# A change to a kernel

A Trainium2 kernel in raw Bass. Each change is traced through the code before it is run; then its result is given, and at the end why.

## The inputs

From the reference program:

~~~python
kernel_name = 'mk_cond_seq_d4_seqx_r4_7df1fe'
~~~

The reference program's inputs, by name, type and shape:

~~~text
x: float32 [4, 512, 512]
itok_B_17_1546: int32 [4]
itok_B_1_2: int32 [4]
_lenS: int32 [4]
L0_cond_Wq: float32 [512, 512]
L0_cond_Wk: float32 [512, 512]
L0_cond_Wv: float32 [512, 512]
L0_cond_Wp: float32 [512, 512]
L0_cond_bp: float32 [512]
L0_cond_cW1: float32 [512, 2048]
L0_cond_cb1: float32 [2048]
L0_cond_cW2: float32 [2048, 512]
L0_cond_cb2: float32 [512]
L0_cond_mW1: float32 [1024, 2048]
L0_cond_mb1: float32 [2048]
L0_cond_mW2: float32 [2048, 512]
L0_cond_mb2: float32 [512]
L1_cond_W_down: float32 [3, 512, 256]
L1_cond_b_down: float32 [3, 256]
L1_cond_W_up: float32 [3, 256, 512]
L1_cond_b_up: float32 [3, 512]
L1_cond_gamma: float32 [3, 512]
L1_cond_beta: float32 [3, 512]
L2_cond_Wq: float32 [512, 512]
L2_cond_Wk: float32 [512, 512]
L2_cond_Wv: float32 [512, 512]
L2_cond_Wp: float32 [512, 512]
L2_cond_bp: float32 [512]
L2_cond_cW1: float32 [512, 2048]
L2_cond_cb1: float32 [2048]
L2_cond_cW2: float32 [2048, 512]
L2_cond_cb2: float32 [512]
L2_cond_mW1: float32 [1024, 2048]
L2_cond_mb1: float32 [2048]
L2_cond_mW2: float32 [2048, 512]
L2_cond_mb2: float32 [512]
L3_cond_W_down: float32 [3, 512, 256]
L3_cond_b_down: float32 [3, 256]
L3_cond_W_up: float32 [3, 256, 512]
L3_cond_b_up: float32 [3, 512]
L3_cond_ln_w: float32 [3, 512]
L3_cond_ln_b: float32 [3, 512]
~~~

## The kernel

This version passes the check below. Parts that the changes do not touch are left out, as marked.

~~~python
from contextlib import ExitStack
import numpy as np
import concourse.bass as bass
from concourse import mybir
F32, F32R, I32 = mybir.dt.float32, mybir.dt.float32r, mybir.dt.int32
ACT, ALU, AX = mybir.ActivationFunctionType, mybir.AluOpType, mybir.AxisListType
P = 128
D = 512
T = 512
KT = D // P
HID = 2048
HC = 256
MC = HC // P
CH = HID // HC
BATCHES, GROUP, LAYERS, ROLES = 4, 2, 2, 3
ROUNDS = LAYERS * BATCHES // GROUP
EPS = 1e-5
SCALE = float(D) ** -0.5
PIECE = 1024
BLK = 256
STAGE_BLOCKS = 7
A11, A12, S1, S2, A22, S3, S4 = range(7)
UP_AT = {A11: 0, A12: 1, S1: 2, S2: 3, S3: 4, A22: 5, S4: 6}
DOWN_AT = {A11: 0, S1: 1, S2: 2, A12: 3, S3: 4, A22: 5, S4: 6}
PARTS = {"A": ((0, 4), (4, 3)), "C": ((0, 4), (4, 3)), "D": ((0, 3), (3, 4))}
# ... lines 26 to 29 left out
FOLDS = 2 * LAYERS
N_FOLD = 4 * FOLDS
SLOTS = 2 * CH
LASTS = (CH - 1, SLOTS - 1)
M_Y0, M_V0, M_S0, M_Y1, M_V1, M_T0, M_S1 = range(0, 28, KT)
M_O0, M_T1, M_O1 = (28, 29, 34, 35), 30, (36, 37, 38, 39)
M_ATT = 40
S_Y0, S_V0, S_Y1, S_V1, S_P0, S_P1 = range(0, 24, KT)
S_ATT = 24
Q1, Q5, Q6, Q2, Q7, Q4, Q3 = range(7)
PRODUCTS = 7
WEIGHT = {Q1: A11, Q2: A12, Q5: S1, Q6: S2, Q4: A22, Q7: S3, Q3: S4}
# ... lines 42 to 50 left out
RING_GROUP = {("A", 0): 0, ("C", 0): 4, ("A", 1): 8, ("C", 1): 11, ("D", 0): 11, ("D", 1): 14}
RING_D = 14
RING = 18
def ring_of(part):
    at = {}
    for q, block in WEIGHT.items():
        pos = (DOWN_AT if part == "D" else UP_AT)[block]
        for group, (first, n) in enumerate(PARTS[part]):
            if first <= pos < first + n:
                at[q] = RING_GROUP[part, group] + pos - first
    return at
RING_A, RING_C, RING_DQ = ring_of("A"), ring_of("C"), ring_of("D")
# ... lines 63 to 77 left out
ATT_BUILDS = 10
ATT_T = {T1: 1, T3: 2, T2: 3, T4: 4}
# ... lines 80 to 85 left out
def seven(n):
    return CH <= n < SLOTS - 1
def amid(n):
    return CH < n < SLOTS - 1
def counts(per_slot):
    before, total = [], 0
    for n in range(SLOTS):
        before.append(total)
        total += per_slot(n)
    return before, total
# ... lines 96 to 100 left out
ROUND_HSUMS = len(HID_SUMS) * (SLOTS - 1 - CH)
# ... lines 102 to 104 left out
def weight_stream():
    ops, pieces = [], []
    def plain(r, name, at):
        pieces.append(((r, name), at))
        ops.append((r, name))
    def staged_up(r, n):
        pieces.append(((r, "A", n), n % 2 if n < CH else 0))
        if n >= CH:
            pieces.append(((r, "C", n), 1))
    def up(r, n, group):
        if group == 0:
            staged_up(r, n)
        for part in "A" if n < CH else "AC":
            ops.append((r, part, n, group))
    def down(r, n):
        pieces.append(((r, "D", n), 2))
        ops.append((r, "D", n))
    def seven_down(r, n, group):
        if group == 0:
            pieces.append(((r, "D", n), 2))
        ops.append((r, "D", n, group))
# ... lines 126 to 128 left out
    for r in range(ROUNDS):
# ... lines 130 to 141 left out
        for n in range(CH + 1, SLOTS):
            seven_down(r, n - 1, 0)
            ops.append((r, "A", n, 1))
            seven_down(r, n - 1, 1)
            ops.append((r, "C", n, 1))
            if n + 1 < SLOTS:
                up(r, n + 1, 0)
        adapter_down(r)
        down(r, SLOTS - 1)
# ... lines 151 to 157 left out
W_AT = {key: N_FOLD + n + 1 for n, key in enumerate(OPS)}
# ... lines 159 to 161 left out
    LAST_OP[op_key[:3]] = W_AT[op_key]
STAGE_NTH, STAGE_FREE = {}, {}
stage_held, stage_loads = [[], [], []], [0, 0, 0]
for piece_key, stage_at in PIECES:
    stage_loads[stage_at] += 1
# ... lines 167 to 186 stand in the diff
        cursor = [1152]
        def place(name, shape, dt=F32, at=None):
            size = 4
            for n in shape[1:]:
                size *= n
            if at is None:
                at = cursor[0]
                cursor[0] = (at + size + 31) // 32 * 32
            return nc.alloc_sbuf_tensor_at(name, shape, dt, offset=at)
        def sem(name):
            return ctx.enter_context(nc.semaphore(name))
# ... lines 198 to 209 left out
        stage = [place(f"stage{n}", [P, STAGE_BLOCKS, BLK]) for n in range(3)]
        fold_staging = place("fold_staging", [P, 4, PIECE], F32, at=stage_at)
        xs = place("xs", [P, GROUP, KT, T])
        ring = place("ring", [P, 2, RING * BLK], F32R)
# ... lines 214 to 216 left out
        vec = place("vec", [P, LAYERS, NVEC])
        avec = place("avec", [P, LAYERS * BATCHES, NAVEC])
        cbias = place("cbias", [P, LAYERS * BATCHES, KT])
# ... lines 220 to 227 left out
        nmax = place("nmax", [P, GROUP * KT])
        rsum = place("rsum", [P, GROUP * KT])
        rinv = place("rinv", [P, GROUP * KT])
        bank = [ctx.enter_context(nc.psum_tensor(f"bank{i}", [P, 512], F32)) for i in range(4)]
        pair = [ctx.enter_context(nc.psum_tensor(f"bank{i}{i + 1}", [P, 2, 512], F32)) for i in (4, 6)]
# ... lines 233 to 239 stand in the diff
        x_in, x_early, x_res, x_kept = (sem(n) for n in ("x_in", "x_early", "x_res", "x_kept"))
        small_in, role_in, avec_in = sem("small_in"), sem("role_in"), sem("avec_in")
        const_ready, iota_ready, code_ready, hot_ready, cbias_ready = (
            sem(n) for n in ("const_ready", "iota_ready", "code_ready", "hot_ready", "cbias_ready"))
        att_done, at_hi, at_lo = sem("att_done"), sem("at_hi"), sem("at_lo")
        smax_done, nmax_ready, exp_done, rinv_done, p_ready = (
            sem(n) for n in ("smax_done", "nmax_ready", "exp_done", "rinv_done", "p_ready"))
        x_hi, x_lo = sem("x_hi"), sem("x_lo")
        attn_f, attn_t, attn_hi, attn_lo = (sem(n) for n in ("attn_f", "attn_t", "attn_hi", "attn_lo"))
        cms_t, cms_hi, cms_lo = (sem(n) for n in ("cms_t", "cms_hi", "cms_lo"))
        prod_done, down_done, snapped, combined, gelu_done, h_hi, h_lo, added = (
            sem(n) for n in ("prod_done", "down_done", "snapped", "combined", "gelu_done", "h_hi", "h_lo", "added"))
        hid_sum = sem("hid_sum")
        res_added = [sem(f"res_added{b}") for b in range(GROUP)]
        z_ready, z_hi, z_lo = (sem(n) for n in ("z_ready", "z_hi", "z_lo"))
        ada_done, ada_raw, ada_hi, ada_lo, ada_added = (
            sem(n) for n in ("ada_done", "ada_raw", "ada_hi", "ada_lo", "ada_added"))
        sum_step, ls_hi_ready, ls_lo_ready, stat_done, centred, squared, std_ready, rstd_ready, scaled, x_final = (
            sem(n) for n in ("sum_step", "ls_hi_ready", "ls_lo_ready", "stat_done", "centred", "squared",
                             "std_ready", "rstd_ready", "scaled", "x_final"))
        out_done = sem("out_done")
# ... lines 261 to 274 left out
        def block_hi(t, block, j=0, n=2):
            return t[:, HI_AT[block] + j:HI_AT[block] + j + n, :]
        def block_lo(t, block, j=0, n=2):
            return t[:, LO_AT[block] + j:LO_AT[block] + j + n, :]
# ... lines 279 to 288 left out
        def staged(key):
            first, n = PARTS[key[1]][key[3]] if len(key) == 4 else (0, 4)
            return stage[STAGE_OF[key[:3]]][:, first:first + n, :]
        def ring_part(key, h):
            if len(key) == 4:
                at, n = RING_GROUP[key[1], key[3]], PARTS[key[1]][key[3]][1]
            else:
                at, n = RING_D if key[1] == "D" else PLAIN_RING[key[1]], 4
# ... lines 297 to 308 stand in the diff
            return r * ROUND_DOWNS + DOWN_BEFORE[n] + DOWN_ORDER[n + 1 in LASTS].index(q) + 1
        def added_at(r, n, b, m):
            return seven_down_at(r, n, LAST_DRAIN[b, m // 2 * 2]) if seven(n) else plain_down_at(r, n, b, m)
        def down_at(r, n, b):
            return plain_down_at(r, n, b, KT - 1)
        def down_end(r, n):
            return r * ROUND_DOWNS + DOWN_BEFORE[n] + (PRODUCTS if seven(n) else GROUP * KT)
        def prod_at(r, n, q):
            return r * ROUND_PRODUCTS + PROD_BEFORE[n] + UP_ORDER[amid(n)].index(q) + 1
        def plain_at(r, tile):
            return r * ROUND_PRODUCTS + PLAIN_DONE[tile]
        def prod8_at(r, part, q):
            return r * ROUND_PRODUCTS + PROD_BEFORE[CH] + PRODUCTS * part + ORDER8[part].index(q) + 1
# ... lines 322 to 327 left out
        def hidden_at(r, n, tile):
            return r * ROUND_HIDDEN + HID_BEFORE[n] + split_order(n).index(tile) + 1
        def operand_at(r, n, blk):
            return r * ROUND_HIDDEN + HID_BEFORE[n] + HID_SPLIT.index(blk) + 1
# ... lines 332 to 335 left out
        def hsum_at(r, n, blk):
            return r * ROUND_HSUMS + len(HID_SUMS) * (n - CH) + HID_SUMS.index(blk) + 1
        def gelu_at(r, n, tile):
            order = (0, 1, 2, 3) if n == 0 else (0, 2, 3, 1) if amid(n) or n == CH else (0, 3, 1, 2)
            return (r * SLOTS + n) * 4 + order.index(tile) + 1
        block = ctx.enter_context(nc.Block())
        @block.sync
        def _(sp):
            def load(key, src):
# ... lines 345 to 356 stand in the diff
                    sp.wait_ge(fold_out[w], layer * 16 + 16)
# ... lines 358 to 370 stand in the diff
                role = sp.value_load(role_sb[0:1, (r % 2) * GROUP + b:(r % 2) * GROUP + b + 1], min_val=0, max_val=ROLES - 1)
                src = ada_w[bass.ds(((r // 2) * ROLES + role) * 2 + q, 1), :, :].rearrange("a p n -> (a p) n")
                load((r, "du"[q] + str(b)), src)
            def keep_x(r):
                to = x_mid[r] if r < 2 else out[r - 2]
                done = x_kept if r < 2 else out_done
                for n in range(GROUP * KT):
                    sp.wait_ge(x_final, r * GROUP * KT + n + 1)
                    sp.dma_start(to[:, n // KT, n % KT, :], xs[:, n // KT, n % KT, :]).then_inc(done, 16)
            for q in range(N_FOLD):
                if q >= 4:
                    sp.wait_ge(w_lo, q - 3)
                sp.dma_start(fold_staging[:, q % 4, :], fold_w[q - q % 4 + FOLD_ORDER[q % 4]]).then_inc(fold_in[q % 4], 16)
            sp.wait_ge(role_in, 16)
# ... lines 385 to 391 stand in the diff
                    if r - 1 < 2:
                        sp.wait_ge(x_kept, 16 * GROUP * KT * r)
                    else:
# ... lines 395 to 400 stand in the diff
                        load_ada(r, 0, 0)
                        load_ada(r, 1, 0)
                    if n >= CH:
                        load_down(r, n)
                    if CH <= n + 1 < SLOTS:
                        load_up(r, n + 1, "C")
# ... lines 407 to 410 left out
                if r + 1 < ROUNDS:
                    sp.wait_ge(prod_done, prod_at(r, SLOTS - 1, Q3))
                    sp.dma_start(pc[:, :, :, :], x_t[1] if r == 0 else x_mid[r - 1]).then_inc(x_early, 16)
                    load_attend(r + 1)
            keep_x(ROUNDS - 1)
            sp.wait_ge(out_done, 16 * 2 * GROUP * KT)
        @block.gpsimd
        def _(pool):
            pool.memset(ident[:, :], 0.0).then_inc(iota_ready, 1)
            pool.memset(mean_f[:, :], 1.0 / D)
# ... lines 421 to 426 left out
            pool.dma_start(vec[:, :, :], vecs).then_inc(small_in, 16)
            pool.dma_start(code_i[:, :], codes.to_broadcast((P, BATCHES))).then_inc(small_in, 16)
            pool.wait_ge(role_in, 16)
            for n in range(BATCHES):
                role = pool.value_load(role_sb[0:1, n:n + 1], min_val=0, max_val=ROLES - 1)
# ... lines 432 to 453 stand in the diff
                    pool.wait_ge(h_lo, operand_at(r, n, B11))
                    pool.tensor_tensor(raw[:, 0, :], raw[:, 0, :], raw[:, 2, :], ALU.subtract).then_inc(hid_sum, 1)
                elif blk == T3:
                    pool.wait_ge(gelu_done, gelu_at(r, n, 3))
                    pool.wait_ge(hid_sum, hsum_at(r, n, T1))
                    pool.tensor_tensor(raw[:, 2, :], raw[:, 3, :], raw[:, 2, :], ALU.subtract).then_inc(hid_sum, 1)
                elif blk == T2:
                    pool.wait_ge(h_lo, operand_at(r, n, B22))
                    pool.wait_ge(hid_sum, hsum_at(r, n, T3))
                    pool.tensor_tensor(raw[:, 3, :], raw[:, 0, :], raw[:, 3, :], ALU.add).then_inc(hid_sum, 1)
# ... lines 464 to 467 left out
            def residual(r, b):
                if b == 0:
                    if r == 0:
                        pool.wait_ge(x_in, 16)
                    else:
# ... lines 473 to 482 stand in the diff
                residual(r, 0)
                for n in range(CH, SLOTS):
                    if n > CH:
                        hidden_sum(r, n - 1, T4)
                    else:
                        residual(r, 1)
                    sum_ahead(r, n)
                    if n < SLOTS - 1:
# ... lines 491 to 498 stand in the diff
                last = len(parts) - 1
                for n, (lh, ll, rh, rl) in enumerate(parts):
                    if ready:
                        ready(n)
                    pe.matmul(dst, lh, rh, start=start and n == 0, stop=False, skip_group_check=not start)
                    pe.matmul(dst, lh, rl, start=False, stop=False, skip_group_check=not start)
                    done = pe.matmul(dst, ll, rh, start=False, stop=n == last, skip_group_check=not start)
                if done_sem is not None:
                    done.then_inc(done_sem, 1)
            def plain_w(name, lo, hi):
                at = PLAIN_RING[name] * BLK
                return ring[:, 0, at + lo:at + hi], ring[:, 1, at + lo:at + hi]
            def fold(f):
# ... lines 512 to 514 left out
                for m in range(KT):
# ... lines 516 to 518 left out
                    for k in range(KT):
                        lh, ll = operand(0, k)
                        parts.append((lh[:, m * P:(m + 1) * P], ll[:, m * P:(m + 1) * P], *operand(1, k)))
                    tile(bank[4 * (f % 2) + m][:, :], parts, fold_done,
                         (lambda k: pe.wait_ge(w_lo, 4 * f + 2 + k // 2 * 2)) if m == 0 else None)
            def project_y(b, m, dst):
                tile(dst, [(*plain_w(f"A{k // 2}", (k % 2) * D + m * P, (k % 2) * D + (m + 1) * P),
                            half_hi(xa, b, k), half_lo(xa, b, k)) for k in range(KT)], att_done)
            def project_v(b, m, dst):
                tile(dst, [(half_hi(xa, b, k)[:, m * P:(m + 1) * P], half_lo(xa, b, k)[:, m * P:(m + 1) * P],
                            *plain_w(f"U{k // 2}", (k % 2) * D, (k % 2 + 1) * D)) for k in range(KT)], att_done)
# ... lines 530 to 547 left out
            def attend(r):
                before = r - 1
# ... lines 550 to 552 left out
                for m in range(KT):
                    if r == 0:
                        pe.wait_ge(fold_raw, 8 + m + 1)
                    else:
                        pe.wait_ge(ada_added, before * GROUP * KT + KT + m + 1)
                    project_y(0, m, bank[m][:, :])
                if r:
                    norm_stat(before, 0, (4, 5))
                pe.wait_ge(w_lo, W_AT[r, "U1"])
                for m in range(KT):
                    if r == 0:
                        pe.wait_ge(fold_raw, 12 + KT)
                    elif m >= 2:
                        pe.wait_ge(centred, before * GROUP * KT + (m - 1) * KT)
# ... lines 567 to 570 left out
                if r:
                    pe.wait_ge(at_lo, s0 + S_V0 + 2)
                    norm_stat(before, 1, (6, 7))
                pe.wait_ge(x_lo, 4 * r + 4)
                pe.wait_ge(at_lo, s0 + S_V0 + KT)
                for m in range(KT):
                    if r and m >= 2:
                        pe.wait_ge(std_ready, before * GROUP + (m - 1))
# ... lines 579 to 601 left out
            def operand(src, blocks, q):
                return [(ring[:, 0, blocks[q] * BLK + j * P:blocks[q] * BLK + (j + 1) * P],
                         ring[:, 1, blocks[q] * BLK + j * P:blocks[q] * BLK + (j + 1) * P],
                         src[:, HI_AT[OPERAND[q]] + j, :], src[:, LO_AT[OPERAND[q]] + j, :]) for j in range(2)]
            def product(r, n, q):
# ... lines 607 to 609 left out
                def operand_ready(k):
                    if n == 1 and k == 0:
                        pe.wait_ge(attn_lo, r * ATT_BUILDS + ATT_BUILT[OPERAND[q]])
                    if n > CH and k == 2 and q in (Q1, Q7 if n in LASTS else Q3):
                        pe.wait_ge(w_lo, W_AT[r, "C", n, int(q != Q1)])
                tile(bank[BANK[q]][:, :], parts, prod_done, operand_ready, start=q in FRESH)
            def up_plain(r):
                def weights(m, k):
                    at = PLAIN_RING["P"] * BLK + (2 * k + m) * P
# ... lines 619 to 621 left out
                for m in range(2):
                    tile(bank[m][:, :], [(*weights(m, 2 * half + j), xa[:, HI_AT[blk] + j, :], xa[:, LO_AT[blk] + j, :])
                                         for half, blk in enumerate((B11, B21)) for j in range(2)], prod_done)
# ... lines 625 to 631 left out
            def up_parted(r):
                n = CH
                pe.wait_ge(w_lo, W_AT[r, "A", n, 1])
# ... lines 635 to 643 left out
                pe.wait_ge(w_lo, W_AT[r, "C", n, 1])
# ... lines 645 to 647 left out
            def up(r, n, q):
                if q == Q1:
                    pe.wait_ge(w_lo, W_AT[r, "A", n, 0])
                    if n == 1:
                        pe.wait_ge(gelu_done, gelu_at(r, 0, 0))
                    elif n == CH + 1:
# ... lines 654 to 656 left out
                elif q == Q5:
                    if n == 1:
                        pe.wait_ge(gelu_done, gelu_at(r, 0, 1))
                    elif n == CH + 1:
# ... lines 661 to 663 left out
                elif q == Q6:
                    pe.wait_ge(snapped, snap_at_(r, n, COPY_P1))
                elif q in (Q7, Q3):
                    pe.wait_ge(w_lo, W_AT[r, "A", n, 1])
                    pe.wait_ge(snapped, snap_at_(r, n, COPY_U2))
                elif q == Q4:
                    pe.wait_ge(combined, comb_at(r, n, C22))
                product(r, n, q)
            def down_product(r, n, q):
                pe.wait_ge(w_lo, W_AT[r, "D", n, int(q not in (Q1, Q5, Q6))])
                pe.wait_ge(h_lo, operand_at(r, n, OPERAND[q]))
                before = {Q6: Q1, Q7: Q6, Q4: Q7, Q3: Q5, Q2: Q3}
                if q in before:
                    pe.wait_ge(added, seven_down_at(r, n, before[q]))
                elif n > CH:
# ... lines 679 to 682 left out
                two, at, tiles = pair[int(q in (Q5, Q3, Q2))], RING_DQ[q] * BLK, HID_AT[OPERAND[q]]
# ... lines 684 to 687 left out
            def down(r, n, b):
                if b == 0:
                    pe.wait_ge(w_lo, W_AT[r, "D", n])
# ... lines 691 to 693 left out
                for m in range(KT):
                    if b:
                        pe.wait_ge(added, plain_down_at(r, n, 0, m))
                    elif n == SLOTS - 1:
                        pe.wait_ge(added, seven_down_at(r, n - 1, Q4 if m < 2 else Q2))
                    elif n:
                        pe.wait_ge(added, plain_down_at(r, n - 1, 1, m))
                    tile(bank[4 + m][:, :],
                         [(ring[:, 0, (RING_D * BLK + k * D + m * P):(RING_D * BLK + k * D + (m + 1) * P)],
                           ring[:, 1, (RING_D * BLK + k * D + m * P):(RING_D * BLK + k * D + (m + 1) * P)],
# ... lines 704 to 714 left out
            def mlp(r):
                for n in range(SLOTS):
                    if n == 0:
                        up_plain(r)
                    elif n == CH:
                        up_parted(r)
                    elif n < CH:
# ... lines 722 to 733 left out
                    elif n < SLOTS - 1:
# ... lines 735 to 753 left out
            def adapt(r, between=None):
# ... lines 755 to 761 left out
                for b in range(GROUP):
                    pe.wait_ge(w_lo, W_AT[r, f"u{b}"])
                    pe.wait_ge(ada_lo, r * GROUP * MC + MC * (b + 1))
                    for m in range(KT):
                        if b == 0:
                            pe.wait_ge(added, added_at(r, SLOTS - 1, 1, m))
                        tile(bank[(4 if b == 0 else 0) + m][:, :],
                             [(*plain_w(f"u{b}", k * D + m * P, k * D + (m + 1) * P),
# ... lines 770 to 800 left out
        def _(act):
            def split_hi(key):
                piece = key[:3]
                act.wait_ge(stage_in[STAGE_OF[piece]], 16 * STAGE_NTH[piece])
                act.activation(ring_part(key, 0), staged(key), ACT.Copy).then_inc(w_hi, 1)
            def up_hi(r, n, group):
                for part in "A" if n < CH else "AC":
                    split_hi((r, part, n, group))
# ... lines 809 to 827 left out
            def attend(r):
                before, m0, layer, t0 = r - 1, r * M_ATT, r // 2, r * len(ATT_T)
                if r:
                    act.wait_ge(ada_done, before * 12 + 12)
                    split_hi((r, "U1"))
                    norm_sums(before, 0)
                plain_hi(m0 + M_Y0, lambda m: bank[m][:, :], yp_hi)
                x_split(r, 1)
                if r:
                    norm_squares(before)
                    norm_sums(before, 1)
                plain_hi(m0 + M_V0, lambda m: bank[V0_BANKS[m]][:, :], lambda m: half_hi(vc, 0, m))
                exps(r, 0, bank[0:4])
                if r:
                    norm_std(before, (6, 7))
# ... lines 843 to 848 left out
                def attn(b, m):
                    act.wait_ge(att_done, m0 + (M_O0, M_O1)[b][m] + 1)
                    act.activation(pc[:, b, m, :], bank[4 + m][:, :], ACT.Identity,
                                   bias=vec[:, layer, BP + m:BP + m + 1]).then_inc(attn_f, 1)
# ... lines 853 to 889 left out
            def slot8(r):
# ... lines 891 to 893 left out
                split_hi((r, "A", n + 1, 0))
# ... lines 895 to 898 left out
                split_hi((r, "C", n + 1, 0))
# ... lines 900 to 923 left out
            def take(r, n, q, to):
                act.wait_ge(prod_done, prod_at(r, n, q))
                act.activation(to, bank[BANK[q]][:, :], ACT.Copy).then_inc(snapped, 1)
# ... lines 927 to 940 left out
            def sum_hi(r, n, blk):
# ... lines 942 to 944 left out
                elif seven(n - 1):
# ... lines 946 to 948 left out
            def seven_slot(r, n):
                last = n in LASTS
                split_hi((r, "D", n - 1, 0))
                split_hi((r, "A", n, 1))
                act.wait_ge(down_done, down_end(r, n - 2))
                if n == CH + 1:
# ... lines 955 to 961 left out
                    split_hi((r, "D", n - 1, 1))
                else:
                    split_hi((r, "D", n - 1, 1))
# ... lines 965 to 972 left out
                split_hi((r, "C", n, 1))
# ... lines 974 to 977 left out
                if last:
# ... lines 979 to 985 left out
                    split_hi((r, "D", n))
                else:
                    operand_b_hi(r, n, B11)
                    split_hi((r, "A", n + 1, 0))
                    act.wait_ge(combined, comb_at(r, n, C12))
                    gelu(r, n, 2, raw[:, 2, :])
                    split_hi((r, "C", n + 1, 0))
# ... lines 993 to 999 left out
                if last:
# ... lines 1001 to 1006 left out
            def slot(r, n):
                first, last = n == 0, n in LASTS
                if not first:
# ... lines 1010 to 1014 left out
                if not first:
                    split_hi((r, "D", n - 1))
# ... lines 1017 to 1025 left out
                if not first:
                    act.wait_ge(down_done, down_at(r, n - 1, 0))
                hidden_hi(r, n, 0)
                if last:
                    act.wait_ge(down_done, down_at(r, n - 1, 1))
                    hidden_hi(r, n, 3)
                    split_hi((r, "D", n))
# ... lines 1033 to 1037 left out
                if last:
# ... lines 1039 to 1041 left out
            def adapt(r):
# ... lines 1043 to 1047 left out
                act.wait_ge(down_done, down_at(r, SLOTS - 1, 1))
# ... lines 1049 to 1066 left out
            def norm_squares(r):
                for n in range(GROUP * KT):
# ... lines 1069 to 1071 left out
                    elif n >= KT:
# ... lines 1073 to 1078 left out
            def fold_hi(f):
                if f >= 2:
                    act.wait_ge(fold_done, KT * (f - 1))
                for n, q in enumerate(FOLD_ORDER):
                    act.wait_ge(fold_in[n], 16 * (f + 1))
                    act.activation(fold_piece(f, q)[0], fold_stage(n), ACT.Copy).then_inc(w_hi, 1)
            def fold_copy(f):
                if f >= 2:
                    act.wait_ge(fold_out[f % 2], 16)
                for m in range(KT):
                    act.wait_ge(fold_done, KT * f + m + 1)
                    act.activation(pc[:, f % 2, m, :], bank[4 * (f % 2) + m][:, :], ACT.Copy).then_inc(fold_raw, 1)
# ... lines 1091 to 1115 stand in the diff
            fold_copy(0)
            fold_hi(2)
            fold_copy(1)
            fold_hi(3)
            act.wait_ge(x_in, 16)
            x_split(0, 0)
# ... lines 1122 to 1129 stand in the diff
            act.wait_ge(small_in, 32)
            act.wait_ge(avec_in, 16 * LAYERS * BATCHES)
            for r in range(ROUNDS):
# ... lines 1133 to 1140 stand in the diff
                    elif n < CH:
                        slot(r, n)
                    else:
                        seven_slot(r, n)
                adapt(r)
            last = (ROUNDS - 1) * GROUP * KT
            for b in range(GROUP):
                for k in range(KT):
                    act.wait_ge(centred, last + KT * b + k + 1)
                    act.activation(pc[:, b, k, :], xs[:, b, k, :], ACT.Square).then_inc(squared, 1)
                norm_std(ROUNDS - 1, (6, 7), (2, 4), (b,))
            for n in range(GROUP * KT):
                act.wait_ge(scaled, last + n + 1)
# ... lines 1154 to 1157 left out
        @block.vector
        def _(dve):
            def split_lo(key):
                dve.wait_ge(w_hi, W_AT[key])
                dve.tensor_tensor(ring_part(key, 1), staged(key), f32(ring_part(key, 0)), ALU.subtract).then_inc(w_lo, 1)
            def up_lo(r, n, group):
                for part in "A" if n < CH else "AC":
                    split_lo((r, part, n, group))
# ... lines 1166 to 1187 left out
            def x_split(r, b):
                src = xs if r == 0 else pc
                for h, k in enumerate(range(0, KT, 2)):
# ... lines 1191 to 1199 left out
            def attend(r):
                before, m0, s0, t0, f0 = r - 1, r * M_ATT, r * S_ATT, r * ATT_BUILDS, r * GROUP * KT
                step0 = r * len(ATT_T)
                if r:
                    norm_sums(before)
# ... lines 1205 to 1207 left out
                if r:
                    norm_centre(before, 0)
                    norm_centre(before, 1)
                    norm_square_sums(before)
# ... lines 1212 to 1214 left out
                if r:
                    norm_rstd(before, 0)
                split_lo((r, "P"))
                plain_lo(s0 + S_V1, lambda m: bank[m][:, :], lambda m: half_hi(vc, 1, m), lambda m: half_lo(vc, 1, m))
                if r:
                    norm_scale(before, 0)
                plain_lo(s0 + S_P0, lambda m: bank[4 + m][:, :], lambda m: ph_hi[:, m, :], lambda m: ph_lo[:, m, :])
                if r:
                    norm_rstd(before, 1)
                    norm_affine(before, 0)
                softmax(r, 1, m0 + M_S1, bank[0:4])
                if r:
                    norm_scale(before, 1)
                    norm_affine(before, 1)
# ... lines 1229 to 1257 left out
            def slot8(r):
                n = CH
                def combine8(q, to, other):
                    dve.wait_ge(prod_done, prod8_at(r, 1, q))
                    dve.tensor_tensor(to, bank[BANK8[q]][:, :], other, ALU.add).then_inc(combined, 1)
# ... lines 1263 to 1265 left out
                split_lo((r, "A", n + 1, 0))
# ... lines 1267 to 1271 left out
                split_lo((r, "C", n + 1, 0))
# ... lines 1273 to 1277 left out
            def seven_add(r, n, q):
# ... lines 1279 to 1283 left out
                elif n > CH:
# ... lines 1285 to 1288 left out
                if n == CH and q in FIRST_DRAIN:
                    for j in range(2):
                        bias = vec[:, r // 2, MB2 + m + j:MB2 + m + j + 1]
                        if minus:
                            done = dve.scalar_tensor_tensor(acc[:, j, :], acc[:, j, :], bias, src[:, j, :], ALU.add, ALU.subtract)
                        else:
                            done = dve.scalar_tensor_tensor(acc[:, j, :], src[:, j, :], bias, acc[:, j, :], ALU.add, ALU.add)
                elif minus:
                    done = dve.tensor_tensor(acc, acc, src[:, :, :], ALU.subtract)
                else:
                    done = dve.tensor_tensor(acc, src[:, :, :], acc, ALU.add)
                done.then_inc(added, 1)
            def down_add(r, n, b, m):
                dve.wait_ge(down_done, plain_down_at(r, n, b, m))
                src = bank[4 + m][:, :]
                if n == 0:
                    row = 2 * r + b
                    dve.wait_ge(attn_lo, (r + 1) * ATT_BUILDS)
                    done = dve.tensor_scalar(pc[:, b, m, :], src, cbias[:, row, m:m + 1], None, ALU.add)
                else:
                    acc = (pc if n < CH else xs)[:, b, m, :]
                    dve.wait_ge(added, added_at(r, n - 1, b, m))
                    done = dve.tensor_tensor(acc, src, acc, ALU.add)
                done.then_inc(added, 1)
            def combine(r, n, which):
                q, to = (Q7, 3) if which == C22 else (Q3, 2)
                dve.wait_ge(snapped, snap_at_(r, n, COPY_P5))
                dve.wait_ge(prod_done, prod_at(r, n, q))
                dve.wait_ge(h_lo, raw_free(r, n, to))
                if to == 3 and seven(n - 1):
                    dve.wait_ge(hid_sum, hsum_at(r, n - 1, T4))
                dve.tensor_tensor(raw[:, to, :], bank[BANK[q]][:, :], snap[:, 0, :], ALU.add).then_inc(combined, 1)
# ... lines 1321 to 1332 left out
            def seven_slot(r, n):
                last = n in LASTS
                split_lo((r, "D", n - 1, 0))
                if n > CH + 1:
                    seven_add(r, n - 2, Q2)
                split_lo((r, "A", n, 1))
                if n > CH + 1:
                    split_lo((r, "D", n - 1, 1))
# ... lines 1341 to 1344 left out
                else:
# ... lines 1346 to 1351 left out
                    split_lo((r, "D", n - 1, 1))
# ... lines 1353 to 1355 left out
                split_lo((r, "C", n, 1))
                seven_add(r, n - 1, Q3)
                if last:
# ... lines 1359 to 1366 left out
                    split_lo((r, "D", n))
# ... lines 1368 to 1371 left out
                else:
                    hidden_lo(r, n, B11)
                    split_lo((r, "A", n + 1, 0))
# ... lines 1375 to 1377 left out
                    split_lo((r, "C", n + 1, 0))
# ... lines 1379 to 1381 left out
            def slot(r, n):
                first, last = n == 0, n in LASTS
                hidden_lo(r, n - 1, 2)
                hidden_lo(r, n - 1, 3)
                split_lo((r, "D", n - 1))
# ... lines 1387 to 1392 left out
                if last:
# ... lines 1394 to 1396 left out
                    split_lo((r, "D", n))
# ... lines 1398 to 1405 left out
                if not last:
# ... lines 1407 to 1446 left out
            def adapt(r, more):
# ... lines 1448 to 1455 left out
                for b in range(GROUP):
                    for k in range(KT):
                        dve.wait_ge(ada_done, r * 12 + 4 + KT * b + k + 1)
                        dve.scalar_tensor_tensor(xs[:, b, k, :], bank[(4 if b == 0 else 0) + k][:, :],
                                                 avec[:, 2 * r + b, BU + k:BU + k + 1], xs[:, b, k, :],
                                                 ALU.add, ALU.add).then_inc(ada_added, 1)
# ... lines 1462 to 1465 left out
            def norm_sum3(r, what, b, terms, ready):
                at = r * 12 + 6 * what + 3 * b
                for n in range(3):
# ... lines 1469 to 1472 left out
                    dve.tensor_tensor(lsum[:, b, :], lsum[:, b, :] if n else terms(0), terms(n + 1),
                                      ALU.add).then_inc(sum_step, 1)
# ... lines 1475 to 1483 left out
            def norm_centre(r, b, at=None):
                dve.wait_ge(stat_done, r * 4 + (b + 1 if at is None else at))
# ... lines 1486 to 1499 left out
            def norm_affine(r, b):
                row = 2 * r + b
                for k in range(KT):
                    dve.wait_ge(scaled, r * GROUP * KT + KT * b + k + 1)
                    dve.tensor_scalar(xs[:, b, k, :], xs[:, b, k, :], avec[:, row, GA + k:GA + k + 1],
                                      avec[:, row, BE + k:BE + k + 1], ALU.mult, ALU.add).then_inc(x_final, 1)
# ... lines 1506 to 1524 left out
            for layer in range(LAYERS):
                for n in range(BATCHES):
                    dve.tensor_tensor(cbias[:, BATCHES * layer + n, :], hot[:, n, :], vec[:, layer, CB2:CB2 + KT],
                                      ALU.add).then_inc(cbias_ready, 1)
            dve.wait_ge(avec_in, 16 * LAYERS * BATCHES)
            dve.wait_ge(cbias_ready, LAYERS * BATCHES)
# ... lines 1531 to 1555 left out
def kernel(**inputs):
# ... lines 1557 to 1562 left out
    fold_w, cms_w, mod_w, vecs = [], [], [], []
# ... lines 1564 to 1591 left out
~~~

## The check

Each version is built for the chip and then run in the instruction-level simulator with its race detector on. The run must end, and the outputs must be finite and agree with the reference within bounds. A version can fail by a data race, a semaphore race, a deadlock, NaN or inf, wrong values, a read of memory that it has not written, or a refusal by the build. The simulator fills memory that was never written with NaN and refuses most reads of bytes that still belong to an earlier tile.

## Change 1, to the kernel above

~~~diff
--- before.py
+++ after.py
@@ -167,20 +167,30 @@
     STAGE_NTH[piece_key] = stage_loads[stage_at]
     STAGE_FREE[piece_key] = LAST_OP[stage_held[stage_at][-1]] if stage_held[stage_at] else N_FOLD
     stage_held[stage_at].append(piece_key)
-PREPARED = {}
+PIECES_READY = []
 for prep_n in range(1, SLOTS):
-    PREPARED[prep_n] = [("A", prep_n)]
+    PIECES_READY.append(("A", prep_n))
     if prep_n >= CH:
-        PREPARED[prep_n].append(("C", prep_n))
+        PIECES_READY.append(("C", prep_n))
         if seven(prep_n - 1):
-            PREPARED[prep_n].append(("D", prep_n - 1))
-COPIES = {"A": 4, "C": 4, "D": 4, "E": 7}
-PIECE_AT = {piece: n for n, piece in enumerate(p for ps in PREPARED.values() for p in ps if p[0] != "E")}
-AHEAD = 4
+            PIECES_READY.append(("D", prep_n - 1))
+PIECE_AT = {piece: n for n, piece in enumerate(p for p in PIECES_READY if p[0] != "E")}
+COPIES = {"A": 7, "C": 7, "D": 4, "E": 7}
+EARLY = (2, 3)
+BATCHES_READY, READY_IN = {}, {}
+for prep_layer in range(LAYERS):
+    prep_left = list(PIECES_READY)
+    for prep_n in range(-len(EARLY) if prep_layer == 0 else 0, SLOTS):
+        prep_size = EARLY[prep_n] if prep_n < 0 else 2 if prep_n < CH else 3
+        BATCHES_READY[prep_layer, prep_n], prep_left = prep_left[:prep_size], prep_left[prep_size:]
+        for piece in BATCHES_READY[prep_layer, prep_n]:
+            READY_IN[prep_layer, piece] = prep_n
+def batch_count(layer, n, per_piece):
+    return sum(per_piece(kind) for before in range(layer + 1) for kind, _ in BATCHES_READY.get((before, n), ()))
 PLAIN_RING = {"P": 4, "A0": 0, "A1": 4, "U0": 8, "U1": 14, "d0": 0, "d1": 4, "u0": 8, "u1": 14}
 def build(nc, x_t, codes, roles, fold_w, cms_w, mod_w, ada_w, vecs, avecs, out):
     folded = nc.dram_tensor("folded", (FOLDS, 2, P, PIECE), F32, kind="Internal").ap()
-    ready_w = nc.dram_tensor("ready_w", (LAYERS, len(PIECE_AT), P, STAGE_BLOCKS, BLK), F32, kind="Internal").ap()
+    ready_w = nc.dram_tensor("ready_w", (LAYERS, len(PIECE_AT), STAGE_BLOCKS, P, BLK), F32, kind="Internal").ap()
     x_mid = nc.dram_tensor("x_mid", (2, P, GROUP, KT, T), F32, kind="Internal").ap()
     ctx = ExitStack()
     with ctx:
@@ -233,7 +243,8 @@
         bank += [two[:, j, :] for two in pair for j in range(2)]
         stage_in = [sem(f"stage_in{n}") for n in range(3)]
         w_hi, w_lo = sem("w_hi"), sem("w_lo")
-        copied, summed_once, prepared = ({n: sem(f"{name}{n}") for n in PREPARED} for name in ("copied", "summed_once", "prepared"))
+        copied, summed_once, prepared = ({n: sem(f"{name}{n + len(EARLY)}") for n in range(-len(EARLY), SLOTS - 1)}
+                                         for name in ("copied", "summed_once", "prepared"))
         fold_in = [sem(f"fold_in{i}") for i in range(4)]
         fold_done, fold_raw = sem("fold_done"), sem("fold_raw")
         fold_out = [sem("fold_out0"), sem("fold_out1")]
@@ -297,12 +308,9 @@
             return ring[:, h, at * BLK:(at + n) * BLK].rearrange("p (k n) -> p k n", k=n)
         def ready_piece(layer, kind, n):
             return ready_w[layer, PIECE_AT[kind, n], :, :, :]
-        def prepared_in(r, n):
-            if r == 0 and 1 <= n and n + AHEAD < SLOTS:
-                return 0, n + AHEAD
-            if r % 2 and r // 2 + 1 < LAYERS and 1 <= n < SLOTS:
-                return r // 2 + 1, n
-            return None
+        def batch_in(r, n):
+            layer = 0 if r == 0 else r // 2 + 1 if r % 2 else LAYERS
+            return layer if BATCHES_READY.get((layer, n)) else None
         def plain_down_at(r, n, b, m):
             return r * ROUND_DOWNS + DOWN_BEFORE[n] + b * KT + m + 1
         def seven_down_at(r, n, q):
@@ -345,12 +353,38 @@
                 at = STAGE_OF[key]
                 sp.wait_ge(w_lo, STAGE_FREE[key])
                 sp.dma_start(stage[at][:, 0:4, :].rearrange("p k n -> p (k n)"), src).then_inc(stage_in[at], 16)
-            def load_ready(key, slot):
+            def load_ready(key):
                 layer, at = key[0] // 2, STAGE_OF[key]
                 to = stage[at]
+                n = READY_IN[layer, key[1:]]
                 sp.wait_ge(w_lo, STAGE_FREE[key])
-                sp.wait_ge(prepared[slot], 32 * len(PREPARED[slot]) * (layer + 1))
-                sp.dma_start(to[:, :, :], ready_piece(layer, *key[1:])).then_inc(stage_in[at], 16)
+                sp.wait_ge(prepared[n], 16 * batch_count(layer, n, lambda kind: 2))
+                sp.dma_start(to[:, :, :], ready_piece(layer, *key[1:]).rearrange("b p n -> p b n")).then_inc(stage_in[at], 16)
+            def prepare(layer, slot):
+                under = ((A11, 0, 0), (A12, 0, 1), (S4, 0, 1), (S1, 1, 0), (S3, 1, 0), (S2, 1, 1), (A22, 1, 1))
+                for kind, n in BATCHES_READY[layer, slot]:
+                    to = ready_piece(layer, kind, n)
+                    if n < CH:
+                        piece = cms_w[2 * (layer * CH + n) + (kind == "E"), :, :]
+                    else:
+                        piece = mod_w[3 * (layer * CH + n - CH) + "ACD".index(kind), :, :]
+                    if kind == "D":
+                        halves = piece.rearrange("p (k m n) -> p k m n", k=2, m=2)
+                        for first, last, m in ((A11, A12, 0), (S1, S2, 1), (S3, A22, 1)):
+                            first, last = DOWN_AT[first], DOWN_AT[last]
+                            sp.dma_start(to[first:last + 1:last - first, :, :].rearrange("b p n -> p b n"),
+                                         halves[:, :, m, :]).then_inc(copied[slot], 16)
+                        sp.dma_start(to[DOWN_AT[S4], :, :], halves[:, 1, 0, :]).then_inc(copied[slot], 16)
+                    elif kind == "E":
+                        chunks = cms_w[2 * (layer * CH + n - 1) + 1, :, :], piece
+                        for block, m, k in under:
+                            sp.dma_start(to[DOWN_AT[block], :, :].rearrange("p (k n) -> p k n", k=2),
+                                         chunks[k].rearrange("p (k m n) -> p k m n", k=2, m=2)[:, :, m, :]).then_inc(copied[slot], 16)
+                    else:
+                        halves = piece.rearrange("p (k m n) -> p k m n", k=4, m=2)
+                        for block, m, k in under:
+                            sp.dma_start(to[UP_AT[block], :, :].rearrange("p (k n) -> p k n", k=2),
+                                         halves[:, 2 * k:2 * k + 2, m, :]).then_inc(copied[slot], 16)
             def load_attend(r):
                 layer = r // 2
                 for w, names in enumerate((("A0", "A1"), ("U0", "U1"))):
@@ -358,13 +392,13 @@
                     for q, name in enumerate(names):
                         load((r, name), folded[2 * layer + w, q, :, :])
             def load_up(r, n, part="A"):
-                load_ready((r, part, n), n)
+                load_ready((r, part, n))
             def load_down(r, n):
                 layer = r // 2
                 if n < CH:
                     load((r, "D", n), cms_w[2 * (layer * CH + n) + 1, :, :])
                 elif seven(n):
-                    load_ready((r, "D", n), n + 1)
+                    load_ready((r, "D", n))
                 else:
                     load((r, "D", n), mod_w[3 * (layer * CH + n - CH) + 2, :, :])
             def load_ada(r, b, q):
@@ -385,7 +419,12 @@
             load_attend(0)
             for r in range(ROUNDS):
                 load((r, "P"), cms_w[2 * (r // 2) * CH, :, :])
+                if r == 0:
+                    sp.wait_ge(fold_out[1], 16 * LAYERS)
+                    prepare(0, -2)
                 load_up(r, 1)
+                if r == 0:
+                    prepare(0, -1)
                 load_down(r, 0)
                 if r:
                     keep_x(r - 1)
@@ -395,6 +434,8 @@
                         sp.wait_ge(out_done, 16 * GROUP * KT)
                     sp.dma_start(xs[:, :, :, :], x_t[1] if r == 1 else x_mid[r - 2]).then_inc(x_res, 16)
                 for n in range(1, SLOTS):
+                    if batch_in(r, n - 1) is not None:
+                        prepare(batch_in(r, n - 1), n - 1)
                     if n + 1 < SLOTS:
                         load_up(r, n + 1)
                     else:
@@ -432,22 +473,24 @@
                 for layer in range(LAYERS):
                     pool.dma_start(avec[:, BATCHES * layer + n, :],
                                   avecs[bass.ds(role + ROLES * layer, 1), :, :].rearrange("a p n -> (a p) n")).then_inc(avec_in, 16)
+            def rows(w, block):
+                return w[block, :, :].rearrange("(g q) n -> g (q n)", q=2048 // w.shape[2])
             def sum_once(layer, slot):
-                pool.wait_ge(copied[slot], 16 * sum(COPIES[kind] for kind, _ in PREPARED[slot]) * (layer + 1))
-                for kind, n in PREPARED[slot]:
+                pool.wait_ge(copied[slot], 16 * batch_count(layer, slot, COPIES.get))
+                for kind, n in BATCHES_READY[layer, slot]:
                     w, at = ready_piece(layer, kind, n), UP_AT if kind in ("A", "C") else DOWN_AT
                     for block, more in ((S1, A22), (S3, A11), (S4, A22)):
-                        pool.dma_start(w[:, at[block], :], w[:, at[more], :], accum_op=ALU.add).then_inc(summed_once[slot], 16)
+                        pool.dma_start(rows(w, at[block]), rows(w, at[more]), accum_op=ALU.add, max_dma_last_dim=8192).then_inc(summed_once[slot], 16)
             def sum_twice(layer, slot):
-                pool.wait_ge(summed_once[slot], 48 * len(PREPARED[slot]) * (layer + 1))
-                for kind, n in PREPARED[slot]:
+                pool.wait_ge(summed_once[slot], 16 * batch_count(layer, slot, lambda kind: 3))
+                for kind, n in BATCHES_READY[layer, slot]:
                     w, at = ready_piece(layer, kind, n), UP_AT if kind in ("A", "C") else DOWN_AT
                     for block in (S2, S4):
-                        pool.dma_start(w[:, at[block], :], w[:, at[S3], :], accum_op=ALU.add).then_inc(prepared[slot], 16)
+                        pool.dma_start(rows(w, at[block]), rows(w, at[S3]), accum_op=ALU.add, max_dma_last_dim=8192).then_inc(prepared[slot], 16)
             def sum_ahead(r, n):
                 for step, before in ((sum_twice, 2), (sum_once, 1)):
-                    if prepared_in(r, n - before):
-                        step(*prepared_in(r, n - before))
+                    if n >= before and batch_in(r, n - before) is not None:
+                        step(batch_in(r, n - before), n - before)
             def hidden_sum(r, n, blk):
                 if blk == T1:
                     pool.wait_ge(gelu_done, gelu_at(r, n, 2))
@@ -473,10 +516,9 @@
                         pool.wait_ge(x_res, 16 * r)
                 pool.wait_ge(added, added_at(r, CH - 1, b, KT - 1))
                 pool.dma_start(xs[:, b, :, :], pc[:, b, :, :], accum_op=ALU.add).then_inc(res_added[b], 16)
-            for early in range(1, AHEAD + 1):
-                sum_once(0, early)
-            for early in range(1, AHEAD + 1):
-                sum_twice(0, early)
+            for step in (sum_once, sum_twice):
+                for early in range(-len(EARLY), 0):
+                    step(0, early)
             for r in range(ROUNDS):
                 for n in range(1, CH):
                     sum_ahead(r, n)
@@ -491,8 +533,6 @@
                         hidden_sum(r, n, T1)
                         hidden_sum(r, n, T3)
                         hidden_sum(r, n, T2)
-                for n in (SLOTS, SLOTS + 1):
-                    sum_ahead(r, n)
         @block.tensor
         def _(pe):
             def tile(dst, parts, done_sem, ready=None, start=True):
@@ -1091,25 +1131,6 @@
                 act.wait_ge(fold_raw, KT * (f + 1))
                 act.dma_start(folded[f].rearrange("q p n -> p q n"),
                               pc[:, f % 2, :, :].rearrange("p (q k) n -> p q (k n)", q=2)).then_inc(fold_out[f % 2], 16)
-            def prepare(layer, slot):
-                for kind, n in PREPARED[slot]:
-                    to = ready_piece(layer, kind, n)
-                    if n < CH:
-                        piece = cms_w[2 * (layer * CH + n), :, :]
-                    else:
-                        piece = mod_w[3 * (layer * CH + n - CH) + "ACD".index(kind), :, :]
-                    k, at = (2, DOWN_AT) if kind == "D" else (4, UP_AT)
-                    halves = piece.rearrange("p (k m n) -> p k m n", k=k, m=2)
-                    for first in (at[S1], at[S3]):
-                        act.dma_start(to[:, first:first + 2, :].rearrange("p b (k n) -> p (b k) n", k=k // 2),
-                                      halves[:, :, 1, :]).then_inc(copied[slot], 16)
-                    if kind == "D":
-                        act.dma_start(to[:, at[A11]:at[A12] + 1:at[A12] - at[A11], :], halves[:, :, 0, :]).then_inc(copied[slot], 16)
-                    else:
-                        act.dma_start(to[:, at[A11]:at[A12] + 1, :].rearrange("p b (k n) -> p (b k) n", k=k // 2),
-                                      halves[:, :, 0, :]).then_inc(copied[slot], 16)
-                    act.dma_start(to[:, at[S4], :].rearrange("p (k n) -> p k n", k=k // 2),
-                                  halves[:, k // 2:, 0, :]).then_inc(copied[slot], 16)
             fold_hi(0)
             fold_hi(1)
             act.dma_start(xs[:, :, :, :], x_t[0]).then_inc(x_in, 16)
@@ -1122,8 +1143,6 @@
             fold_copy(2)
             for name in ("A0", "A1", "U0", "U1"):
                 split_hi((0, name))
-            for early in range(1, AHEAD + 1):
-                prepare(0, early)
             fold_copy(3)
             act.wait_ge(fold_out[0], 16 * LAYERS)
             act.wait_ge(fold_out[1], 16 * LAYERS)
@@ -1133,8 +1152,6 @@
                 attend(r)
                 slot0(r)
                 for n in range(1, SLOTS):
-                    if prepared_in(r, n):
-                        prepare(*prepared_in(r, n))
                     if n == CH:
                         cms_build(r)
                         slot8(r)
~~~

### Trace

1. Diff in order.
   - Module level: `PREPARED` becomes a flat `PIECES_READY`, cut into `BATCHES_READY[layer, n]`, with `READY_IN` and `batch_count`; `COPIES` for A and C goes from 4 to 7.
   - `ready_w`: the block axis moves in front of the partition axis.
   - Semaphores `copied`, `summed_once`, `prepared`: keys are now -2..14.
   - `prepared_in` becomes `batch_in`.
   - sync engine: `load_ready` loses its slot argument; `prepare` moves here from the scalar engine. It is called before and after `load_up(r, 1)` in round 0, and at the head of each slot.
   - gpsimd: new `rows` view, new counts, new early loop; the tail `sum_ahead` calls go.
   - scalar engine: `prepare` and its calls are removed.

2. Batches. CH = 2048/256 = 8 and SLOTS = 16. `PIECES_READY` holds A1..A7 (7), A8 and C8 (2), then A and C for n = 9..15 and D for n = 8..14 (21), so 30 pieces.
   - Layer 0: slot -2 takes `EARLY[-2]` = 2 (A1, A2) and slot -1 takes `EARLY[-1]` = 3 (A3, A4, A5). Slots 0..7 take 2 each (16) and slots 8, 9, 10 take 3 each (9), giving 30.
   - Layer 1: 16 in slots 0..7, then 3, 3, 3, 3, 2 in slots 8..12, giving 30.
   - Every piece has a batch, and every used slot lies in the semaphore keys -2..14. Do the removed tail calls lose a step? The last batch is slot 12, and its `sum_twice` comes at n = 14 < 16. Nothing is lost.

3. Copy counts. For A or C, `under` has 7 entries with one increment of `copied[slot]` each, so 7. For D, three pairs plus S4 make 4. These match `COPIES`. `sum_once` adds three per piece and `sum_twice` two, matching the lambdas 3 and 2. Totals across layers accumulate in `batch_count`, and the semaphores are never cleared, so the counts agree.

4. Contents of the copies. For A, `halves` is [128, 4, 2, 128].
   - The old code put k = 0,1 with m = 1 into S1 and S3, k = 2,3 with m = 1 into S2 and A22, m = 0 into A11 and A12, and k = 2,3 with m = 0 into S4. The new `under` tuples give the same.
   - For D, `to[0:4:3]` names blocks 0 and 3 (A11, A12), `to[1:3:1]` names S1 and S2, `to[4:6:1]` names S3 and A22, and S4 takes `halves[:, 1, 0, :]`. These also match.
   - Destination shapes are [128, 2, 128] for A and [128, 2, 256] for D's three pairs, equal to their sources. Values are right.

5. Accumulates. `rows` gives q = 2048 // 256 = 8, so [16, 2048] fp32 for one contiguous block; both operands take the same view, so elements pair up. The Trainium skill gives 2048 as the CCE element limit on trn2 and places accumulating DMAs on GpSimd; both hold. Does `sum_twice` on S4 overlap the `sum_once` add into S4? The wait on `summed_once[slot]` for the full batch total separates them. Within one step the destinations differ and no source is also a destination. This closes. What `max_dma_last_dim` does is not printed.

6. The first wait on the sync queue. `sp.wait_ge(fold_out[1], 16 * LAYERS)` needs 32, that is, the stores of folds 1 and 3 by the scalar engine. Could that wait on sync work placed later? `fold_copy(3)` follows the splits of A0, A1, U0 and U1, whose loads come from `load_attend(0)`, already issued. The 16 fold loads are also earlier. From the printed lines the wait can be met.

7. After it the sync engine's order in round 0 is:
   - `prepare(0, -2)`: 14 copies, `copied[-2]` reaches 224.
   - `load_up(r, 1)` → `load_ready((0, "A", 1))`. Here `READY_IN[0, ("A", 1)]` = -2, so it executes `sp.wait_ge(prepared[n], 16 * batch_count(layer, n, lambda kind: 2))`, which is `prepared[-2]` ≥ 64.
   - only then `prepare(0, -1)`: 21 copies, `copied[-1]` reaches 336.

   The wait sits on the sync instruction stream, so none of the `prepare(0, -1)` copies is issued before it passes.

8. Who raises `prepared[-2]`? Only `sum_twice(0, -2)` on gpsimd. The gpsimd stream is
   `for step in (sum_once, sum_twice):` / `for early in range(-len(EARLY), 0):` / `step(0, early)`.
   Unrolled: `sum_once(0, -2)`, `sum_once(0, -1)`, `sum_twice(0, -2)`, `sum_twice(0, -1)`.
   - `sum_once(0, -2)` waits for `copied[-2]` ≥ 16·14 = 224, which is met.
   - `sum_once(0, -1)` waits for `copied[-1]` ≥ 16·21 = 336. Its value is 0, because the 21 copies stand behind the sync engine's wait.
   - `sum_twice(0, -2)`, the only source of `prepared[-2]`, stands behind that gpsimd wait.

9. Is there a way out of the cycle? Could another engine write `copied[-1]`? The scalar engine's `prepare` is removed, and its early loop `for early in range(1, AHEAD + 1)` with it; the sync engine is the only caller left. Could `prepared[-2]` rise elsewhere? `sum_ahead` calls `step(..., n - before)` only when `n >= before`, so its slot is at least 0, and it comes later on gpsimd anyway. Could slot -1 be empty, making its wait zero? Step 2 gives it three pieces. Could gpsimd pass its wait early? The wait is an instruction of the same stream, ahead of the DMAs it guards. The old code issued all early copies on the scalar engine, so the sync engine's wait did not hold them back; that separation is gone. The cycle is sync (`prepared[-2]`) → gpsimd (`copied[-1]`) → sync.

10. Remaining places. In round 1 layer 1's batch k raises `copied[k]` again. The sync engine has already waited on `prepared[k]` for layer 0 in round 0, which follows gpsimd's `copied[k]` wait, so that reuse is ordered. Round 1 waits on layer 0's total ask for a value the sync engine has already seen. Layer 1 writes a different part of `ready_w`. Semaphores grow from 45 to 51 in this group.

11. Weighing. Shapes, counts and contents close, and no race precedes the stop. The one fault is the ordering of the two early batches: gpsimd sums both once before finishing the first, while the sync engine withholds the second batch's copies until the first is finished. No timing avoids it, since every link is program order on one queue or a wait with a single source. Forecast: the run stops in round 0 with the sync engine waiting for `prepared[-2]` and gpsimd for `copied[-1]`; the other engines starve behind the missing load of A1.

Verdict before the run: it deadlocks (chance of passing: 2 in 100).

### Result

The version deadlocked.

~~~text
DeadlockException: Deadlock detected!
simulate(): machine quiescent with 60 timeline(s) still parked — deadlock:
  core 0 I-13563: parked on SemWait { wait: SyncWait { sync_type: semaphore, id: 101, ant_name: Some("stage_in1"), wait_mode: sem_ge_imm, wait_value: Some(48), wait_reg: None }, receive_overhead_ns: 8 }
  core 0 I-141: parked on SemWait { wait: SyncWait { sync_type: semaphore, id: 139, ant_name: Some("prepared0"), wait_mode: sem_ge_imm, wait_value: Some(64), wait_reg: None }, receive_overhead_ns: 0 }
  core 0 I-1458: parked on SemWait { wait: SyncWait { sync_type: semaphore, id: 106, ant_name: Some("copied1"), wait_mode: sem_ge_imm, wait_value: Some(336), wait_reg: None }, receive_overhead_ns: 8 }
[cut]
~~~

## Trying a fix

Steps 7 and 8 found it. In the message, `prepared0` at 64 is slot -2's semaphore, awaited before A1 loads; `copied1` at 336 is slot -1's, awaited by gpsimd in `sum_once(0, -1)`. `stage_in1` at 48 is likely the scalar engine lacking A1. One repair is to let `sum_twice(0, -2)` precede that gpsimd wait.

~~~diff
--- before.py
+++ after.py
@@ -517,6 +517,6 @@
                 pool.wait_ge(added, added_at(r, CH - 1, b, KT - 1))
                 pool.dma_start(xs[:, b, :, :], pc[:, b, :, :], accum_op=ALU.add).then_inc(res_added[b], 16)
-            for step in (sum_once, sum_twice):
-                for early in range(-len(EARLY), 0):
+            for early in range(-len(EARLY), 0):
+                for step in (sum_once, sum_twice):
                     step(0, early)
             for r in range(ROUNDS):
~~~

gpsimd now finishes slot -2 from its 14 copies, so `prepared[-2]` reaches 64, A1 loads and the sync engine issues slot -1's 21 copies. No count changes, and the waits between copy, first sum and second sum stay. Later batches are copied at the head of slot n and finished at n + 2, before their loads. What remains is a second fault that the stop hid, in the moved copies, the accumulates or round 1's reuse of the semaphores; none is seen. Chance of passing: 86 in 100.

The patched version passed the check.

The run confirms the order of the two early batches as the fault; the patched version was not run on a chip. The patch cures it and gives up no overlap: slot -1's first sums could never precede slot -2's second ones. The forecast's "copied at the head of slot n" is off by one: `prepare(batch_in(r, n - 1), n - 1)` copies batch n at the head of slot n + 1. No other place needs mending.

## Why change 1 failed

The rule is program order on an in-order queue: whatever raises a semaphore must not stand behind a wait that only the waiter's later instructions can satisfy. It comes from the code's order; the Trainium skill lists an unsatisfiable set of waits as a hang cause, so a chip would hang too (not run). Before the change gpsimd also ran all early first sums ahead of the second ones, but the scalar engine issued the copies, so sync's wait on `prepared` did not hold them back.

The trace in hindsight. Step 8 decided it, by unrolling the gpsimd loop against the sync order in step 7; step 9 closed the ways out. The recount of 30 pieces, 14 and 21 copies, and 45 to 51 semaphores holds. Step 5 left `max_dma_last_dim` open; the patched version keeps those lines, so build and simulator accept them there, which says nothing of a chip. Step 6 found the `fold_out[1]` wait satisfiable, and the pass bears that out. No second fault showed.

To carry over. When copies move onto a queue that also waits for their processed result, unroll both queues' early batches and check that the consumer finishes the batch being waited for before it waits on copies issued after that wait.
